# A change to a kernel

A Trainium2 kernel in raw Bass. Each change is traced through the code before it is run; then its result is given, and at the end why.

## The inputs

The reference program's inputs, by name, type and shape:

~~~text
L0_attn_hidden_states: float32 [2, 1024, 256]
L0_attn_Wqkv_w: float32 [4096, 256]
L0_attn_Wqkv_b: float32 [4096]
L0_attn_lambda_q1: float32 [128]
L0_attn_lambda_k1: float32 [128]
L0_attn_lambda_q2: float32 [128]
L0_attn_lambda_k2: float32 [128]
L0_attn_subln_w: float32 [256]
L0_attn_out_w: float32 [256, 2048]
L0_attn_out_b: float32 [256]
L0_ffn_W1: float32 [1024, 256]
L0_ffn_W2: float32 [256, 1024]
L0_ffn_W3: float32 [1024, 256]
L1_attn_Wq: float32 [256, 256]
L1_attn_bq: float32 [256]
L1_attn_Wk: float32 [256, 256]
L1_attn_bk: float32 [256]
L1_attn_Wv: float32 [256, 256]
L1_attn_bv: float32 [256]
L1_attn_Wo: float32 [256, 256]
L1_attn_bo: float32 [256]
L1_ffn_w12: float32 [8, 256, 256]
L1_ffn_w3: float32 [8, 256, 128]
L1_ffn_router_w: float32 [8, 256]
L1_ffn_expert_bias: float32 [8]
L1_ffn_sw1: float32 [1024, 256]
L1_ffn_sw2: float32 [1024, 256]
L1_ffn_sw3: float32 [256, 1024]
~~~

## The kernel

This version passes the check below. Parts that the changes do not touch are left out, as marked.

~~~python
from contextlib import ExitStack
import numpy as np
import concourse.bass as bass
from concourse import mybir
F32 = mybir.dt.float32
F32R = mybir.dt.float32r
BF16 = mybir.dt.bfloat16
ACT = mybir.ActivationFunctionType
ALU = mybir.AluOpType
AX = mybir.AxisListType
P = 128
B, T, HID = 2, 1024, 256
NT = T // P
KC = HID // P
HALF = 512
EPS = 1e-5
D0 = 128
GROUPS0 = 4
HEADS0 = 8
E0 = 2 * D0
LAMBDA_INIT = float(0.8 - 0.6 * np.exp(-0.3 * 1))
SCALE0 = float(D0 ** -0.5)
PROJ0 = 2 * D0 + 2 * 2 * D0 + E0
UNITS0 = 12
SPLIT_STEPS = (4, 5, 7, 12)
V_STEPS = 4
STEPS0 = 2 * NT
HEADS1, D1 = 16, 16
GROUPS1 = 4
SLOT1 = 64
PIECES1 = 12
MAX_ROW = 32
SCALE1 = float(D1 ** -0.5)
CH_F0, CH_SHARED, CH_ROUTED = 8, 8, 8
EXPERTS = 8
CHUNKS = CH_F0 + CH_SHARED + CH_ROUTED
QUAD = 4
FFN_COLS = 2 * KC * P + HID
def build(nc, d):
    with ExitStack() as ctx:
        program(nc, d, ctx)
def program(nc, d, ctx):
    def sem(name):
        return ctx.enter_context(nc.semaphore(name))
    def sb(name, shape, dt=F32, scope=ctx):
        return scope.enter_context(nc.sbuf_tensor(name, shape, dt))
    ps = [ctx.enter_context(nc.psum_tensor(f"ps{i}", [P, 2 * HALF], F32)) for i in range(4)]
    ring = [ps[0][:, 0:HALF], ps[0][:, HALF:], ps[1][:, 0:HALF], ps[1][:, HALF:]]
    xt_bank = [ps[2][:, 0:HALF], ps[2][:, HALF:], ps[3][:, 0:HALF], ps[3][:, HALF:]]
    X = sb("X", [P, NT, HID])
    XT_h = sb("XT_h", [P, KC, T], F32R)
    XT_l = sb("XT_l", [P, KC, T], F32R)
# ... lines 53 to 56 left out
    subln = sb("subln", [P, KC])
# ... lines 58 to 67 left out
    bva = sb("bva", [P, E0])
# ... lines 69 to 84 left out
    with ExitStack() as s:
        O = sb("O", [P, NT, 4, E0], F32, s)
# ... lines 87 to 93 left out
        V_h = sb("V_h", [P, NT, E0], F32R, s)
        V_l = sb("V_l", [P, NT, E0], F32R, s)
# ... lines 96 to 104 left out
        Wo_raw = sb("Wo_raw", [P, 4, HID], F32, s)
        Wo_h = sb("Wo_h", [P, 4, HID], F32R, s)
        Wo_l = sb("Wo_l", [P, 4, HID], F32R, s)
# ... lines 108 to 121 left out
    QS = sb("QS", [P, 4, T], F32R, s)
    nmax1_cols = sb("nmax1_cols", [P, NT, P], F32R, s)
    with ExitStack() as s:
# ... lines 125 to 132 left out
        LG = Hf[0]
# ... lines 134 to 142 left out
    with ExitStack() as s:
# ... lines 144 to 150 left out
        KS = sb("KS", [P, 2, T], F32R, s)
        PT = sb("PT", [P, PIECES1, HALF], F32, s)
# ... lines 153 to 164 left out
    wo_in = sem("wo_in")
# ... lines 166 to 191 left out
    pj_mm = sem("pj_mm")
    pj_hi = sem("pj_hi")
    pj_dve = sem("pj_dve")
    v_hi = sem("v_hi")
    v_lo = sem("v_lo")
# ... lines 197 to 209 left out
    wo_scaled = sem("wo_scaled")
    wo_hi = sem("wo_hi")
    wo_lo = sem("wo_lo")
# ... lines 213 to 219 left out
    y_mm = sem("y_mm")
# ... lines 221 to 276 left out
    y1_mm = sem("y1_mm")
    def pass3(pe, out, a_h, a_l, b_h, b_l, start, stop, **kw):
        nc.tensor.matmul(out, a_h, b_h, start=start, stop=False, **kw)
        nc.tensor.matmul(out, a_h, b_l, start=False, stop=False, **kw)
        return nc.tensor.matmul(out, a_l, b_h, start=False, stop=stop, **kw)
    def tile(i, n=P):
        return slice(i * n, (i + 1) * n)
    def key_span(i):
        w = (i + 1) * P
        return [(a, min(max(w, a + 2 * P), a + HALF)) for a in range(0, w, HALF)]
    def tail0(last):
        u = [("u", i) for i in range(0 if last else UNITS0)]
        return [("t", STEPS0 - 2), *u[0:2], ("v", STEPS0 - 3), *u[2:4], ("t", STEPS0 - 1), ("v", STEPS0 - 2),
                *u[4:8], ("v", STEPS0 - 1), *u[8:]]
    def out0(s, late):
        t = 2 * (s - NT) + 1
        if s == NT - 1:
            return [("t", 0)] if late else []
        if not NT <= s < NT + NT // 2:
            return []
        return [("t", i) for i in (t + late,) if i < NT] + [("y", t - 1 + late)]
    def slot1(j, last):
        order = """t0 a0 uk0 t1 a1 uq0 t2 a2 zk0 t3 a3 zq0 n1 o0 uk1 t4 a4 t5 a5 uq1 v0 zk1 c0 t6 a6 zq1 n0 t7 a7
                   t8 a8 t9 a9 v1 t10 t11 a10 a11 v2 c1""".split()
        tokens = [(x.rstrip("0123456789"), int(x.lstrip("abcdefghijklmnopqrstuvwxyz"))) for x in order]
        dropped = set()
        if last and j == 3:
            dropped |= {("a", k) for k in range(PIECES1)} | {("n", 0)}
        if j % 2 == 1 or (last and j == 2):
            dropped |= {(k, h) for k in ("uk", "uq", "zk", "zq") for h in range(2)}
        if j == 0:
            dropped |= {("o", 0)}
        return [t for t in tokens if t not in dropped] + ([("end", 0)] if j == 3 else [])
# ... lines 310 to 312 left out
    def quads(eng, n, body):
        if n > 2:
            with eng.Fori(0, n - 1) as q:
                body(q, False)
        else:
            body(0, False)
        body(n - 1, True)
    def a_piece(k):
        i, a = (k, 0) if k < 4 else (4 + (k - 4) // 2, (k - 4) % 2 * HALF)
        z = min((i + 1) * P, a + HALF)
        return i, a, z, max(z, a + 2 * P)
    def t_piece(k):
        kb = k % 4 + (4 if k >= 8 else 0)
        half = 0 if k < 4 else HALF
        return kb, max(half, kb * P), half + HALF
    LN_B = 4 * NT
    UNITS_IT = UNITS0 + NT
    R_B = 20
    CONSTS = 9
    block = ctx.enter_context(nc.Block())
    @block.sync
    def _(sp):
        def load_wa(g):
            sp.dma_start(Wa_raw[:], d["wa"][g]).then_inc(wa_in, 16)
        def load_ba(g):
            sp.dma_start(ba[:], d["ba"][g]).then_inc(ba_in, 16)
            sp.dma_start(bva[:], d["bva"][g].partition_broadcast(P)).then_inc(ba_in, 16)
        def load_wb(g):
            sp.dma_start(Wb_raw[:], d["wb"][g]).then_inc(wb_in, 16)
        def load_bb(g):
            sp.dma_start(bb[:], d["bb"][g]).then_inc(bb_in, 16)
            sp.dma_start(alibi[:], d["alibi"][g]).then_inc(bb_in, 16)
        def load_chunk(b, c, j, down):
            cc = b * CHUNKS + c
            sp.wait_ge(fw_lo, cc + 1)
            sp.dma_start(Fw_raw[j % 2][:, 0:2 * KC * P], d["fa"][c]).then_inc(fw_in[j % 2], 16)
            sp.dma_start(Fw_raw[j % 2][:, 2 * KC * P:], down).then_inc(fw_in[j % 2], 16)
        def load_x(b):
            sp.dma_start(Xn[:], d["x"][b].rearrange("(t p) n -> p t n", p=P)).then_inc(x_in, 16)
# ... lines 352 to 409 left out
    def _(pe):
# ... lines 411 to 423 left out
        def wait_xt(b, k):
            pe.wait_ge(xt_lo, LN_B // 2 * b + 4 * k + 4)
        def project0(it, u):
            if u == 0:
                pe.wait_ge(wa_lo, 4 * it + 4)
            if u < UNITS0:
                if u >= 4:
                    pe.wait_ge(pj_dve, UNITS_IT * it + u - 3)
                w, n = tile(u // 2), tile(u % 2, HALF)
                for c in range(KC):
                    mm = pass3(pe, ring[u % 4], Wa_h[:, c, w], Wa_l[:, c, w], XT_h[:, c, n], XT_l[:, c, n],
                               c == 0, c == KC - 1)
            else:
                t, w = u - UNITS0, slice(UNITS0 // 2 * P, PROJ0)
                if t >= 2:
                    pe.wait_ge(pj_dve, UNITS_IT * it + u - 1)
                for c in range(KC):
                    mm = pass3(pe, ring[u % 2 * 2 + 1][:, 0:E0], XT_h[:, c, tile(t)], XT_l[:, c, tile(t)],
                               Wa_h[:, c, w], Wa_l[:, c, w], c == 0, c == KC - 1)
            mm.then_inc(pj_mm, 1)
        def out_transpose(it, t):
            pe.wait_ge(on_done, NT * it + t + 1)
            if t >= 1:
                pe.wait_ge(ot_lo, NT * it + t)
            for c in range(4):
                mm = nc.tensor.transpose(ps[3][:, HALF + c * P:HALF + (c + 1) * P], On[t % 2][:, c // 2, tile(c % 2)],
                                         ident[:])
            mm.then_inc(ot_ps, 1)
        def out_product(it, t):
            if t == 0:
                pe.wait_ge(wo_lo, it + 2)
            pe.wait_ge(ot_lo, NT * it + t + 1)
            for c in range(4):
                mm = pass3(pe, ring[t % 2 * 2 + 1][:, 0:HID], OT_h[t % 2][:, c, :], OT_l[t % 2][:, c, :], Wo_h[:, c, :],
                           Wo_l[:, c, :], c == 0, c == 3)
            mm.then_inc(y_mm, 1)
        def attn0_group(b, g, out, last):
            it = b * GROUPS0 + g
            def project_out(s, late):
                for kind, t in out0(s, late) if out else ():
                    if kind == "t":
                        out_transpose(it - 1, t)
                    else:
                        if t >= 2:
                            pe.wait_ge(y_added, 3 * NT * b + NT * (g - 1) + t - 1)
                        out_product(it - 1, t)
            def scores(n):
                h, i = n // NT, n % NT
                if out and n == NT + NT // 2:
                    pe.wait_ge(y_added, 3 * NT * b + NT * g)
                if n == 0:
                    pe.wait_ge(pj_dve, UNITS_IT * it + UNITS0)
                if n == V_STEPS:
                    pe.wait_ge(pj_dve, UNITS_IT * it + UNITS_IT)
                for m in range(2):
                    if n >= 1:
                        pe.wait_ge(exp_done[m], STEPS0 * it + n)
                    for a, z in key_span(i):
                        mm = pass3(pe, ps[m][:, a:z], Q_h[:, h, m, tile(i)], Q_l[:, h, m, tile(i)],
                                   K_h[:, m, a:z], K_l[:, m, a:z], True, True)
                    mm = nc.tensor.matmul(ps[m][:, tile(i)], ident_bf[:], mask_bf[:],
                                          start=False, stop=True, skip_group_check=True)
                    mm.then_inc(s_ready[m], 1)
            def weigh_values(n):
                i = n % NT
                if n < NT:
                    pe.wait_ge(v_lo, NT * it + n + 1)
                pe.wait_ge(pt_lo, STEPS0 * it + n + 1)
                if n >= 1:
                    pe.wait_ge(o_done, STEPS0 * it + n)
                for kb in range(i + 1):
                    mm = pass3(pe, ps[3][:, 0:E0], PT_h[n % 2][:, tile(kb)], PT_l[n % 2][:, tile(kb)], V_h[:, kb, :], V_l[:, kb, :],
                               kb == 0, kb == i)
                mm.then_inc(pv_done, 1)
            def transpose_p(n):
                pe.wait_ge(p_ready, STEPS0 * it + n + 1)
                if n >= 1:
                    pe.wait_ge(pt_lo, STEPS0 * it + n)
                for kb in range(n % NT + 1):
                    mm = nc.tensor.transpose(ps[2][:, tile(kb)], E1[n % 2][:, tile(kb)], ident[:])
                mm.then_inc(pt_ps, 1)
            for s in range(STEPS0):
                if s >= 2:
                    transpose_p(s - 2)
                scores(s)
                if s < V_STEPS:
                    project0(it, UNITS0 + 2 * s)
                    project0(it, UNITS0 + 2 * s + 1)
                project_out(s, 0)
                if s >= 3:
                    weigh_values(s - 3)
                project_out(s, 1)
            for kind, n in tail0(last):
                if kind == "u":
                    if n % 2 == 0 and n < 4:
                        pe.wait_ge(exp_done[n // 2], STEPS0 * it + STEPS0)
                    project0(it + 1, n)
                elif kind == "t":
                    transpose_p(n)
                else:
                    weigh_values(n)
        def attn0_out(b):
            it = b * GROUPS0 + GROUPS0 - 1
            out_transpose(it, 0)
            for t in range(NT):
                if t + 1 < NT:
                    out_transpose(it, t + 1)
                if t >= 2:
                    pe.wait_ge(z_done, LN_B * b + t - 1)
                out_product(it, t)
        def gate_up(b, c, j):
            cc = b * CHUNKS + c
            pe.wait_ge(fw_lo, cc + 3)
            for h in range(2):
                pe.wait_ge(gu_used, 2 * cc + h + 1)
                for k, ready in ((0, gate_mm), (1, up_mm)):
                    for kc in range(KC):
                        w, n = tile(k * KC + kc), tile(h, HALF)
                        mm = pass3(pe, ps[2 + h][:, tile(k, HALF)], Fw_h[j][:, w], Fw_l[j][:, w],
                                   XT_h[:, kc, n], XT_l[:, kc, n], kc == 0, kc == KC - 1)
                    mm.then_inc(ready, 1)
        def down(b, c, j):
            cc = b * CHUNKS + c
            w = slice(2 * KC * P, FFN_COLS)
            for t in range(NT):
                if t % 4 == 0:
                    pe.wait_ge(h_lo, 2 * cc + t // 4 + 5)
                mm = pass3(pe, ring[t // 2][:, tile(t % 2, HID)], H_h[j % 2][:, tile(t)], H_l[j % 2][:, tile(t)],
                           Fw_h[j][:, w], Fw_l[j][:, w], False, True, skip_group_check=True)
                if t in (1, 3, 5):
                    mm.then_inc(y_bank, 1)
            mm.then_inc(down_mm, 1)
        def ffn(b, layer, c0, chunks):
            def body(q, last):
                for j in range(QUAD):
                    c = q * QUAD + (c0 + j)
                    if not (last and j == QUAD - 1):
                        gate_up(b, c + 1, (j + 1) % QUAD)
                    if j == 0:
                        pe.wait_ge(y_zero, 2 * b + layer + 1)
                    down(b, c, j)
# ... lines 565 to 571 left out
        def values1(b, t):
            if t == 0:
                pe.wait_ge(wv_lo, b + 1)
                wait_xt(b, 2)
            if t >= 2:
                pe.wait_ge(v1_done, NT * b + t - 1)
            for c in range(KC):
                mm = pass3(pe, ring[2 + t % 2][:, 0:HID], XT_h[:, c, tile(t)], XT_l[:, c, tile(t)], Wv_h[:, 0, c, :],
                           Wv_l[:, 0, c, :], c == 0, c == KC - 1)
            mm.then_inc(v1_mm, 1)
# ... lines 582 to 595 left out
        def score_piece(H, j, k):
            if k == 0 and j % 2 == 0:
                pe.wait_ge(ks_done, H + 3)
                pe.wait_ge(qs_done, H + 3)
            pe.wait_ge(a_used, PIECES1 * H + k + 1)
            i, a, z, scored = a_piece(k)
            bank = ps[0][:, tile(k % 2, HALF)]
            mm = nc.tensor.matmul(bank[:, 0:scored - a], QS[:, j, tile(i)], KS[:, j // 2, a:scored], start=True, stop=True)
            if z == (i + 1) * P:
                mm = nc.tensor.matmul(bank[:, z - P - a:z - a], ident_bf[:], mask_bf[:], start=False, stop=True,
                                      skip_group_check=True)
            mm.then_inc(a_ready, 1)
        def max_rows(H, h):
            pe.wait_ge(nm_lo, 2 * H + h + 1)
            for i in range(4):
                mm = nc.tensor.transpose(ps[3][:, tile(i)], nmax1_cols[:, 4 * h + i, :].bitcast(F32), ident[:])
            mm.then_inc(nt_ps, 1)
        def attn1_group(b, g, last):
            it = b * GROUPS1 + g
            def score_piece_t(H, j, k):
                if k in (0, 4):
                    pe.wait_ge(n_done, 2 * H + (2 if k else 1))
                pe.wait_ge(t_used, PIECES1 * H + k + 1)
                kb, a, z = t_piece(k)
                bank, base = ps[1][:, tile(k % 2, HALF)], z - HALF
                n = min(a, z - 2 * P)
                mm = nc.tensor.matmul(bank[:, n - base:], KS[:, j // 2, tile(kb)], QS[:, j, n:z], start=True, stop=True)
                if a == kb * P:
                    mm = nc.tensor.matmul(bank[:, a - base:a - base + P], mask_bf[:], ident_bf[:], start=False, stop=True,
                                          skip_group_check=True)
                mm.then_inc(t_ready, 1)
            def weigh_values(H, j, rd):
                pe.wait_ge(t_used, PIECES1 * H + 4 * rd + 4 + 2)
                if rd == 0:
                    pe.wait_ge(vs_done, H + 1)
                if rd < 2:
                    pe.wait_ge(ots_done[rd], H + 1)
                for c in range(4):
                    kb, a, z = t_piece(4 * rd + c)
                    mm = nc.tensor.matmul(ps[2][32 * c:32 * c + 32, a:z], Vs[:, kb, j, :],
                                          PT[:, 4 * rd + c, a - (z - HALF):], start=rd < 2, stop=True,
                                          skip_group_check=rd == 2, tile_position=(0, 32 * c))
                mm.then_inc(pv1_done, 1)
            def output(H, pieces):
                pe.wait_ge(uk_full, pieces)
                for h in range(2):
                    pe.wait_ge(ots_done[h], H + 2)
                for t in range(NT):
                    mm = nc.tensor.matmul(ps[3][:, HALF + t * 32:HALF + t * 32 + 32], OTs[:, tile(t)], isum[:],
                                          start=True, stop=True)
                mm.then_inc(o_ps, 1)
            for j in range(4):
                H = it * 4 + j
# ... lines 649 to 739 left out
    def _(act):
        def x_parts(b, k):
            for j in range(NT // 2):
                act.wait_ge(xt_ps, LN_B // 2 * b + 4 * k + j + 1)
                nc.scalar.activation(XT_h[:, :, tile(j, 2 * P)], xt_bank[j].rearrange("p (c n) -> p c n", c=KC),
                                     ACT.Copy).then_inc(xt_hi, 1)
        def ln_sqrt(b, k):
            for h in range(2):
                act.wait_ge(ln_ag, LN_B * b + NT * k + 4 * h + 4)
                nc.scalar.activation(sd[:, tile(h, 4)], mv[:, tile(h, 4), 1], ACT.Sqrt, bias=eps_col[:]).then_inc(ln_sd, 1)
        def split_wa(it, i):
            if i == 0:
                act.wait_ge(wa_in, 16 * it + 16)
                q = slice(2 * D0, UNITS0 // 2 * D0)
                nc.scalar.mul(Wa_raw[:, :, q], Wa_raw[:, :, q], SCALE0).then_inc(wa_scaled, 1)
                act.wait_ge(wa_scaled, it + 1)
            part = (slice(None), i // 2, tile(i % 2, PROJ0 // 2))
            nc.scalar.copy(Wa_h[part], Wa_raw[part]).then_inc(wa_hi, 1)
        def scale_ba(it):
            act.wait_ge(ba_in, 32 * it + 32)
            nc.scalar.mul(ba[:, 2:6], ba[:, 2:6], SCALE0).then_inc(ba_scaled, 1)
            act.wait_ge(ba_scaled, it + 1)
        def take0(it, u):
            if u < UNITS0:
                act.wait_ge(pj_mm, UNITS_IT * it + u + 1)
                dst = K_h[:, u // 2, tile(u % 2, HALF)] if u < 4 else \
                    Q_h[:, (u - 4) // 4, (u - 4) // 2 % 2, tile(u % 2, HALF)]
                nc.scalar.activation(dst, ring[u % 4], ACT.Identity, bias=ba[:, u // 2:u // 2 + 1]).then_inc(pj_hi, 1)
        def out_root(it):
            act.wait_ge(or_var, it + 1)
            nc.scalar.activation(orms[:, 1], orms[:, 0], ACT.Sqrt).then_inc(or_act, 1)
        def out_high(it, t):
            if t >= 2:
                act.wait_ge(y_mm, NT * it + t - 1)
            act.wait_ge(ot_ps, NT * it + t + 1)
            nc.scalar.copy(OT_h[t % 2][:], ps[3][:, HALF:].rearrange("p (c n) -> p c n", c=4)).then_inc(ot_hi, 1)
        def attn0_group(b, g, out, last):
            it = b * GROUPS0 + g
            def project_out(s, late):
                for kind, t in out0(s, late) if out else ():
                    if kind == "t":
                        out_high(it - 1, t)
            def high(n):
                w = (n % NT + 1) * P
                act.wait_ge(pt_ps, STEPS0 * it + n + 1)
                if n >= 2:
                    act.wait_ge(pv_done, STEPS0 * it + n - 1)
                nc.scalar.copy(PT_h[n % 2][:, 0:w], ps[2][:, 0:w]).then_inc(pt_hi, 1)
            def squares(n):
                act.wait_ge(o_done, STEPS0 * it + n + 1)
                act.wait_ge(sq_done, STEPS0 * it + n + 1)
                nc.scalar.activation(sq_junk[:].unsqueeze(1), O[:, n % NT, bass.ds(g % 2 * 2 + n // NT, 1), :], ACT.Square,
                                     accum_out=ssq[:, bass.ds(g % 2 * STEPS0 + n, 1)]).then_inc(sq_done, 1)
            for s in range(STEPS0):
                if s >= 2:
                    high(s - 2)
                w = (s % NT + 1) * P
                for m, e in ((0, E1[s % 2]), (1, E2[s % 2])):
                    if m == 1:
                        project_out(s, 0)
                    act.wait_ge(nmax_ready[m], STEPS0 * it + s + 1)
                    nc.scalar.activation(e[:, 0:w], ps[m][:, 0:w], ACT.Exp, bias=nmax[:, s % 4, m:m + 1],
                                         accum_out=lsum[:, s % 4, m:m + 1]).then_inc(exp_done[m], 1)
                if s < V_STEPS:
                    for t in (2 * s, 2 * s + 1):
                        act.wait_ge(pj_dve, UNITS_IT * it + UNITS0 + t + 1)
                        nc.scalar.copy(V_h[:, t, :], O[:, t, bass.ds(g % 2 * 2 + 1, 1), :]).then_inc(v_hi, 1)
                if s >= 4:
                    squares(s - 4)
                if out and s == NT - 2:
                    out_root(it - 1)
                project_out(s, 1)
                if s in SPLIT_STEPS:
                    split_wa(it + 1, SPLIT_STEPS.index(s))
                if s == STEPS0 - 1:
                    scale_ba(it + 1)
                if s == NT + NT // 2 + 1:
                    if out:
                        act.wait_ge(y_mm, NT * it)
                    act.wait_ge(wo_scaled, KC * it + KC)
                    nc.scalar.copy(Wo_h[:], Wo_raw[:]).then_inc(wo_hi, 1)
            for kind, n in tail0(last):
                if kind == "u":
                    take0(it + 1, n)
                elif kind == "t":
                    high(n)
                else:
                    squares(n - 1)
            squares(STEPS0 - 1)
        def attn0_out(b):
            it = b * GROUPS0 + GROUPS0 - 1
            out_root(it)
            for t in range(NT):
                out_high(it, t)
        def ffn_split(b, c, j):
            cc = b * CHUNKS + c
            act.wait_ge(fw_in[j % 2], b * (CHUNKS * 16) + (c + (2 - j % 2)) * 16)
            nc.scalar.copy(Fw_h[j][:], Fw_raw[j % 2][:]).then_inc(fw_hi, 1)
        def ffn(b, c0, chunks, routed_from):
            def body(q, last, routed=False):
                for j in range(QUAD):
# ... lines 841 to 845 left out
                    for h in range(2):
# ... lines 847 to 851 left out
                        else:
                            act.wait_ge(gu_used, 2 * cc + h + 3)
                        nc.scalar.copy(H_h[j % 2][:, tile(h, HALF)], Hf[j % 2][:, tile(h, HALF)]).then_inc(h_hi, 1)
            ffn_split(b, c0, 0)
            if routed_from is None:
# ... lines 857 to 862 left out
        def split_wb(it):
            act.wait_ge(wb_in, 16 * it + 16)
            nc.scalar.copy(Wb_h[:], Wb_raw[:]).then_inc(wb_hi, 1)
        def stack1(kind, p, h, it):
            done = 4 * it + 2 * p + h
            if kind == "uq":
                act.wait_ge(bb_in, 32 * it + 32)
                act.wait_ge(u_mm, 2 * done + 2)
                act.wait_ge(qs_done, done + 1)
                nc.scalar.activation(st_q[:], ps[3][:, 0:HALF], ACT.Identity, bias=bb[:, p:p + 1]).then_inc(uq_full, 1)
                act.wait_ge(uq_full, done + 1)
                nc.scalar.mul(neg_q[:], st_q[:], bsel[:, 0:1]).then_inc(uq_neg, 1)
            elif kind == "zk":
                act.wait_ge(uk_full, done + 1)
                nc.scalar.mul(neg_k[:], st_k[:], bsel[:, 1:2]).then_inc(uk_neg, 1)
        def max_rows(H, j, h):
            rows = slice(j % 2 * SLOT1 + MAX_ROW, j % 2 * SLOT1 + MAX_ROW + 2)
            act.wait_ge(nt_ps, 2 * H + h + 1)
            nc.scalar.copy(QS[rows, j, tile(h, HALF)], ps[3][rows, 0:HALF]).then_inc(n_done, 1)
        def attn1_group(b, g, last):
            it = b * GROUPS1 + g
            for j in range(4):
                H = it * 4 + j
# ... lines 886 to 903 left out
        def attn1_out(b):
            for j in range(NT // 2):
                act.wait_ge(o1t_ps, 4 * b + j + 1)
                nc.scalar.copy(O1T_h[:, :, tile(j, 2 * P)],
                               xt_bank[j].rearrange("p (c n) -> p c n", c=KC)).then_inc(o1t_hi, 1)
        def router(b):
            act.wait_ge(rw_in, 16 * b + 16)
            nc.scalar.copy(Rw_h[:], Rw_raw[:]).then_inc(rw_hi, 1)
            act.wait_ge(lg_t, b + 1)
            nc.scalar.activation(ta[:], ps[1][:].rearrange("p (t n) -> p t n", t=NT)[:, :, 0:EXPERTS], ACT.Exp,
                                 scale=-1.0).then_inc(sig_exp, 1)
# ... lines 915 to 955 left out
    def _(dve):
        def x_parts(b, k):
            for j in range(NT // 2):
                dve.wait_ge(xt_hi, LN_B // 2 * b + 4 * k + j + 1)
                n = tile(j, 2 * P)
                nc.vector.tensor_tensor(XT_l[:, :, n], xt_bank[j].rearrange("p (c n) -> p c n", c=KC),
                                        XT_h[:, :, n].bitcast(F32), ALU.subtract).then_inc(xt_lo, 1)
        def residual(b, k, t, y):
            nc.vector.tensor_tensor(X[:, t, :], y, X[:, t, :], ALU.add).then_inc(z_done, 1)
        def stats(b, k, t):
            dve.wait_ge(z_done, LN_B * b + NT * k + t + 1)
            nc.vector.bn_stats(st[:, t, :], X[:, t, :]).then_inc(ln_st, 1)
        def moments(b, k, h):
            dve.wait_ge(ln_st, LN_B * b + NT * k + 4 * h + 4)
            dve.nop(nofuse=True)
            for t in range(4 * h, 4 * h + 4):
                nc.vector.bn_aggr(mv[:, t, :], st[:, t, :]).then_inc(ln_ag, 1)
        def layernorm(b, k, h):
            n = 8 * b + 2 * k + h + 1
            dve.wait_ge(ln_sd, n)
            nc.vector.reciprocal(rstd[:, tile(h, 4)], sd[:, tile(h, 4)]).then_inc(ln_rs, 1)
            dve.wait_ge(ln_rs, n)
            for t in range(4 * h, 4 * h + 4):
                nc.vector.tensor_scalar(X[:, t, :], X[:, t, :], mv[:, t, 0:1], rstd[:, t:t + 1], ALU.subtract,
                                        ALU.mult).then_inc(ln_done, 1)
# ... lines 981 to 993 left out
        def take0(it, u):
            h, l = (K_h, K_l) if u < 4 else (Q_h, Q_l)
            at = (slice(None), u // 2) if u < 4 else (slice(None), (u - 4) // 4, (u - 4) // 2 % 2)
            at += (tile(u % 2, HALF),)
            dve.wait_ge(pj_hi, UNITS0 * it + u + 1)
            nc.vector.scalar_tensor_tensor(out=l[at], in0=ring[u % 4], scalar=ba[:, u // 2:u // 2 + 1],
                                           in1=h[at].bitcast(F32), op0=ALU.add,
                                           op1=ALU.subtract).then_inc(pj_dve, 1)
        def out_mean(it, g):
            dve.wait_ge(sq_done, STEPS0 * it + STEPS0 + 1)
            nc.vector.tensor_scalar(orms[:, 0], ssq[:, bass.ds(g % 2 * STEPS0, STEPS0)], 1.0 / E0, EPS, ALU.mult,
                                    ALU.add).then_inc(or_var, 1)
        def out_rstd(it):
            dve.wait_ge(or_act, it + 1)
            nc.vector.reciprocal(orstd[:], orms[:, 1]).then_inc(or_done, 1)
            dve.wait_ge(or_done, it + 1)
        def out_normalise(it, g, t):
            if t >= 2:
                dve.wait_ge(ot_ps, NT * it + t - 1)
            for h in range(2):
                ins = nc.vector.tensor_scalar(On[t % 2][:, h:h + 1, :], O[:, t, bass.ds(g % 2 * 2 + h, 1), :],
                                              orstd[:, h * NT + t:h * NT + t + 1], None, ALU.mult)
            ins.then_inc(on_done, 1)
        def out_low(it, t):
            dve.wait_ge(ot_hi, NT * it + t + 1)
            nc.vector.tensor_tensor(OT_l[t % 2][:], ps[3][:, HALF:].rearrange("p (c n) -> p c n", c=4),
                                    OT_h[t % 2][:].bitcast(F32), ALU.subtract).then_inc(ot_lo, 1)
        def attn0_group(b, g, out, last):
            it = b * GROUPS0 + g
            def project_out(s, late):
                for kind, t in out0(s, late) if out else ():
                    if kind == "t":
                        out_low(it - 1, t)
                        if 1 <= t < NT - 1:
                            out_normalise(it - 1, g + 1, t + 1)
                    else:
                        dve.wait_ge(y_mm, NT * (it - 1) + t + 1)
                        nc.vector.tensor_tensor(X[:, t, :], ring[t % 2 * 2 + 1][:, 0:HID], X[:, t, :],
                                                ALU.add).then_inc(y_added, 1)
            def mix(n):
                dve.wait_ge(exp_done[1], STEPS0 * it + n + 1)
                nc.vector.reciprocal(rsum[:, n % 8, :], lsum[:, n % 4, :]).then_inc(rsum_ready, 1)
                dve.wait_ge(rsum_ready, STEPS0 * it + n + 1)
                nc.vector.scalar_tensor_tensor(out=mixc[:, n % 4:n % 4 + 1], in0=rsum[:, n % 8, 1:2],
                                               scalar=lsum[:, n % 4, 0:1], in1=neglam[:], op0=ALU.mult,
                                               op1=ALU.mult).then_inc(mix_ready, 1)
            def low(n):
                w = (n % NT + 1) * P
                dve.wait_ge(pt_hi, STEPS0 * it + n + 1)
                nc.vector.tensor_tensor(PT_l[n % 2][:, 0:w], ps[2][:, 0:w], PT_h[n % 2][:, 0:w].bitcast(F32),
                                        ALU.subtract).then_inc(pt_lo, 1)
            def output(n):
                dve.wait_ge(pv_done, STEPS0 * it + n + 1)
                nc.vector.tensor_scalar(O[:, n % NT, bass.ds(g % 2 * 2 + n // NT, 1), :],
                                        ps[3][:, 0:E0].unsqueeze(1), rsum[:, n % 8, 0:1], None,
                                        ALU.mult).then_inc(o_done, 1)
            for s in range(STEPS0):
                if s >= 1:
                    mix(s - 1)
                if out and s == NT - 1:
                    dve.wait_ge(xb_done, 2 * b + 1)
                    out_rstd(it - 1)
                    for t in range(2):
                        out_normalise(it - 1, g + 1, t)
                if s >= 2:
                    low(s - 2)
                for m in range(2):
                    dve.wait_ge(s_ready[m], STEPS0 * it + s + 1)
                    nc.vector.tensor_reduce(nmax[:, s % 4, m:m + 1], ps[m][:, 0:(s % NT + 1) * P], AX.X, ALU.max,
                                            negate=True).then_inc(nmax_ready[m], 1)
                if s < V_STEPS:
                    for t in (2 * s, 2 * s + 1):
                        dve.wait_ge(pj_mm, UNITS_IT * it + UNITS0 + t + 1)
                        nc.vector.tensor_tensor(O[:, t, bass.ds(g % 2 * 2 + 1, 1), :],
                                                ring[t % 2 * 2 + 1][:, 0:E0].unsqueeze(1), bva[:].unsqueeze(1),
                                                ALU.add).then_inc(pj_dve, 1)
                project_out(s, 0)
                if s >= 3:
                    output(s - 3)
                if out and s == NT // 2:
                    out_mean(it - 1, g + 1)
                project_out(s, 1)
            mix(STEPS0 - 1)
            for kind, n in tail0(last):
                if kind == "u":
                    take0(it + 1, n)
                elif kind == "t":
                    low(n)
                else:
                    output(n)
        def attn0_out(b):
            it, g = b * GROUPS0 + GROUPS0 - 1, GROUPS0 - 1
            out_mean(it, g)
            out_rstd(it)
            for t in range(2):
                out_normalise(it, g, t)
            out_low(it, 0)
            def next_tile(t):
                if t + 1 < NT:
                    out_low(it, t + 1)
                if t + 2 < NT:
                    out_normalise(it, g, t + 2)
                dve.wait_ge(y_mm, NT * it + t + 1)
            add_norm(b, 0, next_tile, lambda t: ring[t % 2 * 2 + 1][:, 0:HID])
        def ffn(b, layer, c0, chunks, routed):
# ... lines 1099 to 1104 left out
            with dve.Fori(0, chunks // QUAD) as q:
                for j in range(QUAD):
                    c = q * QUAD + (c0 + j)
                    cc = b * CHUNKS + c
                    for h in range(2):
# ... lines 1110 to 1113 left out
                        nc.vector.tensor_tensor(Hf[j % 2][:, n], ps[2 + h][:, HALF:], silu_g[h][:],
                                                ALU.mult).then_inc(gu_used, 1)
                        if routed:
                            dve.wait_ge(gu_used, 2 * cc + h + 3)
                            dve.wait_ge(comb_in, EXPERTS * 16 * b + EXPERTS * 16)
                            nc.vector.tensor_tensor(Hf[j % 2][:, n], Hf[j % 2][:, n],
                                                    comb_bc[:, bass.ds(q * QUAD + j, 1), tile(h, 4)]
                                                    .rearrange("p e t n -> p (e t n)"), ALU.mult).then_inc(hm_done, 1)
        def ffn_out(b, k, c_end):
            def bank(t):
                if t < 6:
                    dve.wait_ge(y_bank, 3 * CHUNKS * b + 3 * c_end - 2 + t // 2)
                else:
                    dve.wait_ge(down_mm, b * CHUNKS + c_end + 2)
            add_norm(b, k, bank, lambda t: ring[t // 2][:, tile(t % 2, HID)])
        def stack1(kind, p, h, it):
            done, n = 4 * it + 2 * p + h, tile(h, HALF)
            if kind == "uk":
# ... lines 1132 to 1134 left out
                nc.vector.scalar_tensor_tensor(out=st_k[:], in0=ps[3][:, HALF:], scalar=bb[:, 2 + p:3 + p],
                                               in1=alibi[:, p, n], op0=ALU.add, op1=ALU.add).then_inc(uk_full, 1)
            elif kind == "zq":
                dve.wait_ge(uq_neg, done + 1)
# ... lines 1139 to 1161 left out
        def attn1_group(b, g, last):
            it = b * GROUPS1 + g
            def output(H, j):
                o = ps[3][:, HALF:HALF + NT * 32].rearrange("p (t e) -> p t e", t=NT)
                dve.wait_ge(o_ps, H + 1)
                nc.vector.reciprocal(rsum1[:], o[:, :, D1]).then_inc(rs1_done, 1)
                dve.wait_ge(rs1_done, H + 1)
                nc.vector.tensor_tensor(O1[:, :, bass.ds(g * 4 * D1 + j * D1, D1)], o[:, :, 0:D1],
                                        rsum1[:].unsqueeze(2).to_broadcast([P, NT, D1]), ALU.mult).then_inc(o1_done, 1)
            for j in range(4):
                H = it * 4 + j
# ... lines 1173 to 1184 left out
        def attn1_out(b):
            for j in range(NT // 2):
                dve.wait_ge(o1t_hi, 4 * b + j + 1)
                n = tile(j, 2 * P)
                nc.vector.tensor_tensor(O1T_l[:, :, n], xt_bank[j].rearrange("p (c n) -> p c n", c=KC),
                                        O1T_h[:, :, n].bitcast(F32), ALU.subtract).then_inc(o1t_lo, 1)
            dve.wait_ge(xb_done, 2 * b + 2)
            add_norm(b, 2, lambda t: dve.wait_ge(y1_mm, NT * b + t // 2 * 2 + 2),
                     lambda t: ring[t // 2][:, tile(t % 2, HID)])
# ... lines 1194 to 1199 left out
            def then(ins):
                done[0] += 1
                ins.then_inc(rt_dve, 1)
                dve.wait_ge(rt_dve, R_B * b + done[0])
            def over_e(a):
                return a[:].unsqueeze(2).to_broadcast([P, NT, EXPERTS])
            def over_t(a):
                return a[:].unsqueeze(1).to_broadcast([P, NT, EXPERTS])
            def pick_first_best(vals, tmp, dst):
                then(nc.vector.tensor_reduce(tm[:], vals, AX.X, ALU.max))
                then(nc.vector.tensor_tensor(tmp, vals, over_e(tm), ALU.is_equal))
                then(nc.vector.tensor_tensor(tmp, tmp, over_t(first), ALU.mult))
                then(nc.vector.tensor_reduce(tm[:], tmp, AX.X, ALU.max))
                then(nc.vector.tensor_tensor(dst, tmp, over_e(tm), ALU.is_equal))
# ... lines 1214 to 1231 left out
        for n, h in enumerate((1, 2, 4)):
            v, o = (a[:].rearrange("p (g r h) n -> p g r (h n)", r=2, h=h) for a in (src, dst))
            nc.vector.tensor_tensor(o[:, :, 0], v[:, :, 0], v[:, :, 1], ALU.add).then_inc(pre_dve, 1)
            nc.vector.tensor_tensor(o[:, :, 1], v[:, :, 0], v[:, :, 1], ALU.subtract).then_inc(pre_dve, 1)
            dve.wait_ge(pre_dve, 2 + 2 * n)
# ... lines 1237 to 1251 left out
        nc.vector.scalar_tensor_tensor(out=neglam[:], in0=lam_exp[:, 1:2], scalar=-LAMBDA_INIT, in1=lam_exp[:, 0:1],
                                       op0=ALU.add, op1=ALU.subtract).then_inc(pre_dve, 1)
        dve.wait_ge(pre_dve, 14)
        with dve.Fori(0, B) as b:
# ... lines 1256 to 1269 left out
            for kind, n in FIRST1:
                if kind in ("uk", "zq"):
                    stack1(kind, 0, n, b * GROUPS1)
                elif kind == "V":
                    dve.wait_ge(v1_mm, NT * b + n + 1)
                    nc.vector.tensor_tensor(V1[:, n, :], ring[2 + n % 2][:, 0:HID], rows_bc[:, 2, :],
                                            ALU.add).then_inc(v1_done, 1)
                    if n == 0:
                        nc.vector.memset(ps[2][:, 0:HALF], 0.0).then_inc(o_zero, 1)
# ... lines 1279 to 1290 left out
    def _(pool):
        def low(dst, full, high):
            return nc.gpsimd.tensor_tensor(dst, full, high.bitcast(F32), ALU.subtract)
        def split_wa(it, i):
            pool.wait_ge(wa_hi, 4 * it + i + 1)
            part = (slice(None), i // 2, tile(i % 2, PROJ0 // 2))
            low(Wa_l[part], Wa_raw[part], Wa_h[part]).then_inc(wa_lo, 1)
        def attn0_group(b, g):
            it = b * GROUPS0 + g
            for n in range(STEPS0):
                if n < V_STEPS:
                    for t in (2 * n, 2 * n + 1):
                        pool.wait_ge(v_hi, NT * it + t + 1)
                        low(V_l[:, t, :].unsqueeze(1), O[:, t, bass.ds(g % 2 * 2 + 1, 1), :],
                            V_h[:, t, :].unsqueeze(1)).then_inc(v_lo, 1)
                w = (n % NT + 1) * P
                e1, e2 = E1[n % 2][:, 0:w], E2[n % 2][:, 0:w]
                pool.wait_ge(mix_ready, STEPS0 * it + n + 1)
                pool.nop(nofuse=True)
                nc.gpsimd.tensor_scalar(e2, e2, mixc[:, n % 4:n % 4 + 1], 1.0, ALU.mult,
                                        ALU.mult).then_inc(mix_scaled, 1)
                pool.wait_ge(mix_scaled, STEPS0 * it + n + 1)
                nc.gpsimd.tensor_tensor(e1, e1, e2, ALU.add).then_inc(p_ready, 1)
                if n in SPLIT_STEPS:
                    split_wa(it + 1, SPLIT_STEPS.index(n))
                if n == NT + NT // 2:
                    pool.wait_ge(wo_in, 16 * it + 16)
                    pool.nop(nofuse=True)
                    for c in range(KC):
                        w = Wo_raw[:].rearrange("p (h c) n -> p c h n", c=KC)[:, c]
                        nc.gpsimd.tensor_scalar(w, w, subln[:, c:c + 1], 1.0, ALU.mult, ALU.mult).then_inc(wo_scaled, 1)
                if n == NT + NT // 2 + 1:
                    pool.wait_ge(wo_hi, it + 1)
                    low(Wo_l[:], Wo_raw[:], Wo_h[:]).then_inc(wo_lo, 1)
        def add_bias(src, row):
            nc.gpsimd.tensor_tensor(X[:], src[:], rows_bc[:, row, :].unsqueeze(1).to_broadcast([P, NT, HID]),
                                    ALU.add).then_inc(xb_done, 1)
        def ffn(b, c0, chunks):
            def split(c, j):
                pool.wait_ge(fw_hi, b * CHUNKS + c + 1)
                low(Fw_l[j][:], Fw_raw[j % 2][:], Fw_h[j][:]).then_inc(fw_lo, 1)
            def body(q, last):
                for j in range(QUAD):
                    c = q * QUAD + (c0 + j)
                    if not (last and j == QUAD - 1):
                        split(c + 1, (j + 1) % QUAD)
                    for h in range(2):
                        n = tile(h, HALF)
                        pool.wait_ge(h_hi, 2 * (b * CHUNKS + c) + h + 1)
                        low(H_l[j % 2][:, n], Hf[j % 2][:, n], H_h[j % 2][:, n]).then_inc(h_lo, 1)
                    if c0 == 0 and c < len(fills):
                        nc.gpsimd.memset(*fills[c]).then_inc(qs_zero, 1)
            fills = [(QS[:, j].bitcast(F32), 0.0) for j in range(4)] + [(nmax1_cols[:].bitcast(F32), 0.0), (Vs[:], 1.0)]
            split(c0, 0)
            quads(pool, chunks // QUAD, body)
        def split_wb(it):
            pool.wait_ge(wb_hi, it + 1)
            low(Wb_l[:], Wb_raw[:], Wb_h[:]).then_inc(wb_lo, 1)
        def stack1(p, h, it):
            pool.wait_ge(uk_neg, 4 * it + 2 * p + h + 1)
            nc.gpsimd.tensor_tensor(KS[:, p, tile(h, HALF)], st_k[:], neg_k[:].bitcast(F32), ALU.add).then_inc(ks_done, 1)
        def head_values(j, col):
            pool.nop(nofuse=True)
            nc.gpsimd.tensor_copy(Vs[:, :, j, 0:D1], V1[:, :, bass.ds(col, D1)]).then_inc(vs_done, 1)
        def attn1_group(b, g):
            it = b * GROUPS1 + g
            for j in range(4):
                if j == 1:
                    split_wb(it + 1)
                for kind, n in slot1(j, False):
                    if kind == "zk":
                        stack1(1 if j == 0 else 0, n, it + (0 if j == 0 else 1))
                pool.wait_ge(pv1_done, 3 * (it * 4 + j) + 3 + 3)
                head_values(j, (g + 1) * 4 * D1 + j * D1)
# ... lines 1365 to 1378 left out
        with pool.Fori(0, B) as b:
# ... lines 1380 to 1386 left out
            pool.wait_ge(wv_hi, b + 1)
            low(Wv_l[:], Wv_raw[:], Wv_h[:]).then_inc(wv_lo, 1)
            split_wb(b * GROUPS1)
            for h in range(2):
# ... lines 1391 to 1405 left out
def kernel(**inputs):
# ... lines 1407 to 1410 left out
    def rows(w):
        return w.T.reshape(-1, P, w.shape[0]).transpose(1, 0, 2)
    w, bias = a["L0_attn_Wqkv_w"], a["L0_attn_Wqkv_b"]
    nq, nk = 2 * HEADS0 * D0, 2 * GROUPS0 * D0
    wa, ba, bva = [], [], []
# ... lines 1416 to 1450 left out
    def chunks(gate, up):
        return [np.concatenate([rows(g).reshape(P, -1), rows(u).reshape(P, -1)], axis=1)
                for g, u in zip(gate.reshape(-1, P, HID), up.reshape(-1, P, HID))]
# ... lines 1454 to 1462 left out
    arrays = {
# ... lines 1464 to 1472 left out
        "isum": np.tile(np.eye(32, dtype=f32), (4, 1)),
# ... lines 1474 to 1481 left out
    d = {k[3:]: nc.dram_tensor(k, v.shape, F32, kind="ExternalInput").ap() for k, v in arrays.items()}
    d["out"] = nc.dram_tensor("out", (B, T, HID), F32, kind="ExternalOutput").ap()
    d["w2s"] = nc.dram_tensor("w2s", (CH_F0, P, HID), F32, kind="Internal").ap()
    d["combs"] = nc.dram_tensor("combs", (NT * EXPERTS, P), F32, kind="Internal").ap()
# ... lines 1486 to 1489 left out
~~~

## The check

Each version is built for the chip and then run in the instruction-level simulator with its race detector on. The run must end, and the outputs must be finite and agree with the reference within bounds. A version can fail by a data race, a semaphore race, a deadlock, NaN or inf, wrong values, a read of memory that it has not written, or a refusal by the build. The simulator fills memory that was never written with NaN and refuses most reads of bytes that still belong to an earlier tile.

## Change 1, to the kernel above

~~~diff
--- before.py
+++ after.py
@@ -22,8 +22,7 @@
 SCALE0 = float(D0 ** -0.5)
 PROJ0 = 2 * D0 + 2 * 2 * D0 + E0
 UNITS0 = 12
-SPLIT_STEPS = (4, 5, 7, 12)
-V_STEPS = 4
+SPLIT_STEPS = (8, 9, 10, 11)
 STEPS0 = 2 * NT
 HEADS1, D1 = 16, 16
 GROUPS1 = 4
@@ -284,14 +283,18 @@
     def key_span(i):
         w = (i + 1) * P
         return [(a, min(max(w, a + 2 * P), a + HALF)) for a in range(0, w, HALF)]
+    def v_tiles(s):
+        return (2 * s, 2 * s + 1) if s < 2 else (s + 2,) if s + 2 < NT else ()
+    def v_bank(t):
+        return ps[3 - t % 2][:, HALF:HALF + E0]
     def tail0(last):
         u = [("u", i) for i in range(0 if last else UNITS0)]
         return [("t", STEPS0 - 2), *u[0:2], ("v", STEPS0 - 3), *u[2:4], ("t", STEPS0 - 1), ("v", STEPS0 - 2),
-                *u[4:8], ("v", STEPS0 - 1), *u[8:]]
+                *u[4:], ("v", STEPS0 - 1)]
     def out0(s, late):
         t = 2 * (s - NT) + 1
         if s == NT - 1:
-            return [("t", 0)] if late else []
+            return [] if late else [("t", 0)]
         if not NT <= s < NT + NT // 2:
             return []
         return [("t", i) for i in (t + late,) if i < NT] + [("y", t - 1 + late)]
@@ -438,7 +441,7 @@
                 if t >= 2:
                     pe.wait_ge(pj_dve, UNITS_IT * it + u - 1)
                 for c in range(KC):
-                    mm = pass3(pe, ring[u % 2 * 2 + 1][:, 0:E0], XT_h[:, c, tile(t)], XT_l[:, c, tile(t)],
+                    mm = pass3(pe, v_bank(t), XT_h[:, c, tile(t)], XT_l[:, c, tile(t)],
                                Wa_h[:, c, w], Wa_l[:, c, w], c == 0, c == KC - 1)
             mm.then_inc(pj_mm, 1)
         def out_transpose(it, t):
@@ -473,8 +476,6 @@
                     pe.wait_ge(y_added, 3 * NT * b + NT * g)
                 if n == 0:
                     pe.wait_ge(pj_dve, UNITS_IT * it + UNITS0)
-                if n == V_STEPS:
-                    pe.wait_ge(pj_dve, UNITS_IT * it + UNITS_IT)
                 for m in range(2):
                     if n >= 1:
                         pe.wait_ge(exp_done[m], STEPS0 * it + n)
@@ -499,19 +500,23 @@
                 pe.wait_ge(p_ready, STEPS0 * it + n + 1)
                 if n >= 1:
                     pe.wait_ge(pt_lo, STEPS0 * it + n)
+                if n == NT // 2:
+                    pe.wait_ge(pj_dve, UNITS_IT * it + UNITS_IT)
                 for kb in range(n % NT + 1):
                     mm = nc.tensor.transpose(ps[2][:, tile(kb)], E1[n % 2][:, tile(kb)], ident[:])
                 mm.then_inc(pt_ps, 1)
             for s in range(STEPS0):
                 if s >= 2:
                     transpose_p(s - 2)
-                scores(s)
-                if s < V_STEPS:
-                    project0(it, UNITS0 + 2 * s)
-                    project0(it, UNITS0 + 2 * s + 1)
+                if s != NT:
+                    scores(s)
+                for t in v_tiles(s):
+                    project0(it, UNITS0 + t)
                 project_out(s, 0)
                 if s >= 3:
                     weigh_values(s - 3)
+                if s == NT:
+                    scores(s)
                 project_out(s, 1)
             for kind, n in tail0(last):
                 if kind == "u":
@@ -794,36 +799,37 @@
                 if s >= 2:
                     high(s - 2)
                 w = (s % NT + 1) * P
+                if s == NT:
+                    project_out(s, 0)
                 for m, e in ((0, E1[s % 2]), (1, E2[s % 2])):
-                    if m == 1:
+                    if m == 1 and s != NT:
                         project_out(s, 0)
                     act.wait_ge(nmax_ready[m], STEPS0 * it + s + 1)
                     nc.scalar.activation(e[:, 0:w], ps[m][:, 0:w], ACT.Exp, bias=nmax[:, s % 4, m:m + 1],
                                          accum_out=lsum[:, s % 4, m:m + 1]).then_inc(exp_done[m], 1)
-                if s < V_STEPS:
-                    for t in (2 * s, 2 * s + 1):
-                        act.wait_ge(pj_dve, UNITS_IT * it + UNITS0 + t + 1)
-                        nc.scalar.copy(V_h[:, t, :], O[:, t, bass.ds(g % 2 * 2 + 1, 1), :]).then_inc(v_hi, 1)
+                for t in v_tiles(s):
+                    act.wait_ge(pj_dve, UNITS_IT * it + UNITS0 + t + 1)
+                    nc.scalar.copy(V_h[:, t, :], O[:, t, bass.ds(g % 2 * 2 + 1, 1), :]).then_inc(v_hi, 1)
                 if s >= 4:
                     squares(s - 4)
-                if out and s == NT - 2:
+                if out and s == NT - 3:
                     out_root(it - 1)
                 project_out(s, 1)
                 if s in SPLIT_STEPS:
                     split_wa(it + 1, SPLIT_STEPS.index(s))
                 if s == STEPS0 - 1:
                     scale_ba(it + 1)
-                if s == NT + NT // 2 + 1:
-                    if out:
-                        act.wait_ge(y_mm, NT * it)
-                    act.wait_ge(wo_scaled, KC * it + KC)
-                    nc.scalar.copy(Wo_h[:], Wo_raw[:]).then_inc(wo_hi, 1)
             for kind, n in tail0(last):
                 if kind == "u":
                     take0(it + 1, n)
                 elif kind == "t":
                     high(n)
                 else:
+                    if n == STEPS0 - 2:
+                        if out:
+                            act.wait_ge(y_mm, NT * it)
+                        act.wait_ge(wo_scaled, KC * it + KC)
+                        nc.scalar.copy(Wo_h[:], Wo_raw[:]).then_inc(wo_hi, 1)
                     squares(n - 1)
             squares(STEPS0 - 1)
         def attn0_out(b):
@@ -1050,26 +1056,28 @@
             for s in range(STEPS0):
                 if s >= 1:
                     mix(s - 1)
-                if out and s == NT - 1:
+                if out and s == NT - 2:
                     dve.wait_ge(xb_done, 2 * b + 1)
                     out_rstd(it - 1)
                     for t in range(2):
                         out_normalise(it - 1, g + 1, t)
                 if s >= 2:
                     low(s - 2)
+                if s == NT:
+                    project_out(s, 0)
+                    output(s - 3)
                 for m in range(2):
                     dve.wait_ge(s_ready[m], STEPS0 * it + s + 1)
                     nc.vector.tensor_reduce(nmax[:, s % 4, m:m + 1], ps[m][:, 0:(s % NT + 1) * P], AX.X, ALU.max,
                                             negate=True).then_inc(nmax_ready[m], 1)
-                if s < V_STEPS:
-                    for t in (2 * s, 2 * s + 1):
-                        dve.wait_ge(pj_mm, UNITS_IT * it + UNITS0 + t + 1)
-                        nc.vector.tensor_tensor(O[:, t, bass.ds(g % 2 * 2 + 1, 1), :],
-                                                ring[t % 2 * 2 + 1][:, 0:E0].unsqueeze(1), bva[:].unsqueeze(1),
-                                                ALU.add).then_inc(pj_dve, 1)
-                project_out(s, 0)
-                if s >= 3:
-                    output(s - 3)
+                for t in v_tiles(s):
+                    dve.wait_ge(pj_mm, UNITS_IT * it + UNITS0 + t + 1)
+                    nc.vector.tensor_tensor(O[:, t, bass.ds(g % 2 * 2 + 1, 1), :], v_bank(t).unsqueeze(1),
+                                            bva[:].unsqueeze(1), ALU.add).then_inc(pj_dve, 1)
+                if s != NT:
+                    project_out(s, 0)
+                    if s >= 3:
+                        output(s - 3)
                 if out and s == NT // 2:
                     out_mean(it - 1, g + 1)
                 project_out(s, 1)
@@ -1298,11 +1306,10 @@
         def attn0_group(b, g):
             it = b * GROUPS0 + g
             for n in range(STEPS0):
-                if n < V_STEPS:
-                    for t in (2 * n, 2 * n + 1):
-                        pool.wait_ge(v_hi, NT * it + t + 1)
-                        low(V_l[:, t, :].unsqueeze(1), O[:, t, bass.ds(g % 2 * 2 + 1, 1), :],
-                            V_h[:, t, :].unsqueeze(1)).then_inc(v_lo, 1)
+                for t in v_tiles(n):
+                    pool.wait_ge(v_hi, NT * it + t + 1)
+                    low(V_l[:, t, :].unsqueeze(1), O[:, t, bass.ds(g % 2 * 2 + 1, 1), :],
+                        V_h[:, t, :].unsqueeze(1)).then_inc(v_lo, 1)
                 w = (n % NT + 1) * P
                 e1, e2 = E1[n % 2][:, 0:w], E2[n % 2][:, 0:w]
                 pool.wait_ge(mix_ready, STEPS0 * it + n + 1)
@@ -1313,15 +1320,13 @@
                 nc.gpsimd.tensor_tensor(e1, e1, e2, ALU.add).then_inc(p_ready, 1)
                 if n in SPLIT_STEPS:
                     split_wa(it + 1, SPLIT_STEPS.index(n))
-                if n == NT + NT // 2:
-                    pool.wait_ge(wo_in, 16 * it + 16)
-                    pool.nop(nofuse=True)
-                    for c in range(KC):
-                        w = Wo_raw[:].rearrange("p (h c) n -> p c h n", c=KC)[:, c]
-                        nc.gpsimd.tensor_scalar(w, w, subln[:, c:c + 1], 1.0, ALU.mult, ALU.mult).then_inc(wo_scaled, 1)
-                if n == NT + NT // 2 + 1:
-                    pool.wait_ge(wo_hi, it + 1)
-                    low(Wo_l[:], Wo_raw[:], Wo_h[:]).then_inc(wo_lo, 1)
+            pool.wait_ge(wo_in, 16 * it + 16)
+            pool.nop(nofuse=True)
+            for c in range(KC):
+                w = Wo_raw[:].rearrange("p (h c) n -> p c h n", c=KC)[:, c]
+                nc.gpsimd.tensor_scalar(w, w, subln[:, c:c + 1], 1.0, ALU.mult, ALU.mult).then_inc(wo_scaled, 1)
+            pool.wait_ge(wo_hi, it + 1)
+            low(Wo_l[:], Wo_raw[:], Wo_h[:]).then_inc(wo_lo, 1)
         def add_bias(src, row):
             nc.gpsimd.tensor_tensor(X[:], src[:], rows_bc[:, row, :].unsqueeze(1).to_broadcast([P, NT, HID]),
                                     ALU.add).then_inc(xb_done, 1)
~~~

### Trace

**Step 1. Inventory, in diff order.**
- Constants: `SPLIT_STEPS` goes from (4,5,7,12) to (8,9,10,11), and `V_STEPS` is removed.
- `v_tiles(s)`: 0→(0,1), 1→(2,3), 2→4, 3→5, 4→6, 5→7, then none. `v_bank(t)`: even tiles use ps3 high, odd tiles ps2 high.
- `tail0`: units 4..11 now precede `("v", 15)`. `out0`: `("t",0)` moves from late to early at s=7.
- PE: V goes to `v_bank`; the `pj_dve` wait moves from `scores(4)` to `transpose_p(4)`; at s=8 `scores` follows `project_out(8,0)` and `weigh_values(5)`.
- ACT: `project_out(8,0)` precedes both exps; V copies follow `v_tiles`; `out_root` moves to s=5; the Wo_h copy moves to the tail at n=14.
- DVE: rstd and first normalises move to s=6; at s=8 `project_out` and `output(5)` precede the reduces; V adds read `v_bank`.
- Pool: V_l follows `v_tiles`; Wo scaling and Wo_l move after the step loop.

**Step 2. Does the new V schedule keep counts and order?**
Tiles 0..7 each appear once, in order, on all four engines, so `pj_mm`, `pj_dve`, `v_hi` and `v_lo` still get 8 from the V tiles per group. PE waits `pj_dve >= UNITS_IT*it + u - 1` for t>=2. For t=2 this is 13, so tile 0 is taken. For t=4 it is 15 (tiles 0..2), and for t=7 it is 18 (tiles 0..5). Tile t reuses the bank of t-2, so each reuse is covered. `weigh_values(n)` runs at s=n+3 and needs tile n. Tile 4 comes at s=2 and its use at s=7, tile 7 at s=5 and s=10. No wait points forward.

**Step 3. Does ps2 high collide with the P transposes?**
`transpose_p(n)` writes ps2 high only when n%8 >= 4. Transposes 0..3 run at s=2..5 in ps2 low, and ACT `high` and DVE `low` read 512 columns or fewer. Transpose 4, at s=6, first waits `pj_dve >= UNITS_IT*it + UNITS_IT`, so tile 7 has been read. From the other side, tile 1 of the next group follows transpose 15. `weigh_values(15)` waited for `pt_lo` at 16*it+16, and `low(15)` itself waited for `pt_hi`. Both readers are finished.

**Step 4. ps3 high against the output transposes.**
The first user after V is `out_transpose(it-1,0)` at s=7, behind the wait of transpose 4. The last user is transpose 7 at s=11, followed there by `out_product(7)`, which waits `ot_lo` for tile 7. `weigh_values` stays in ps3 low. For g=0 the previous user is the XT bank set. Projection reads XT_l, whose `xt_lo` increments come from the instructions reading those banks. The line that waits before unit 0 of the first group is not printed.

**Step 5. Was the removed wait in `scores(4)` needed?**
It protected ps0 high and ps1 high while V lived there. V has left, so `scores(4)` is guarded by `exp_done` alone, whose last readers of ps[m] are reduce and exp.

**Step 6. At s=8, does `out_product(0)` overwrite scores still being read?**
It writes ring[1], ps0 high, which `scores(7)` filled and which `scores(8)`'s `exp_done[0]` wait used to protect. That wait now comes later. What remains is `ot_lo >= NT*(it-1)+1`. At s=7 ACT runs exp m=0, then `project_out(7,0)` with `out_high(0)`, then exp m=1. `ot_hi` therefore follows exp0(7), DVE `out_low(0)` waits for it, and PE waits for `ot_lo`. The DVE reduce precedes exp0 through `nmax_ready[0]`. The link exp0 → `out_high` is ACT queue order. The Trainium skill's PSUM page calls that queue strict FIFO, but elsewhere it warns that same-engine read-after-write is unsafe without a semaphore, so issue order alone needs more support. Here exp0's read must be finished when the completion of a later ACT instruction is observed. `mix` needs the same kind of completion order: it reads both columns of lsum after `exp_done[1]` only. That is evidence that the checker accepts it, and two full semaphore hops follow. `out_product(1)` uses ps1 high and comes after `scores(8)`, which waits `exp_done[1]`. Ordered, with the `out0` move to early supplying the link.

**Step 7. Trip s=8 for deadlock.**
PE: transpose 6, out-transpose 1 (`on_done` from DVE s=6, `ot_lo` from s=7), product 0, weigh 5, scores 8, out-transpose 2, product 1. ACT: `high(6)`, `out_high(1)`, exps, `squares(4)`, `out_high(2)`, `split_wa(it + 1, 0)`. DVE: `mix(7)`, `low(6)`, `out_low(1)`, `out_normalise(2)`, y 0, `output(5)`, reduces, `out_low(2)`, `out_normalise(3)`, y 1. All three orders match. `if s != NT` prevents a second `output(5)`. Without `out`, only that output moves on DVE. Scores 8..11 reach at most column 511, apart from the products' banks, and scores 12 wait for `y_added`.

**Step 8. Statistics moved a step earlier.**
`out_mean` is DVE s=4; `out_root` is ACT s=5; `out_rstd` is DVE s=6. ACT at s=5 needs reduces 5, tile 7 from DVE s=5 and `output(1)` from s=4, all before DVE s=6. On[0] and On[1] were last read by transposes that `out_low` of the previous output had observed. `xb_done >= 2*b+1` is asked one step sooner. The Pool caller lines are partly left out, but the printed group body of Pool never increments it.

**Step 9. Wa split at 8..11.**
Wa_h is read by the V projections up to s=5. ACT at s=8 has waited `pt_ps` for transpose 6, issued after them; the skill gives matmuls program-order completion. Pool follows `wa_hi`. Four parts still bring `wa_lo` to 4*(it+1)+4 before next unit 0.

**Step 10. Wo in the tail: a cycle?**
Pool finishes n=15, which needs `mix(15)`, issued before DVE's tail. It scales Wo_raw twice, reaching KC*it+KC. ACT reaches `("v",14)` after `high(15)`, copies Wo_h, and Pool makes Wo_l. All eight products of it-1 lie at s<=11, so `y_mm >= NT*it` holds and protects Wo_h and Wo_l. `out_product(it,0)` still waits `wo_lo >= it+2`; the extra one requires an unseen initial increment. The loads on sync are left out. Had a load needed by `scale_ba(it+1)` been queued behind this group's `wo_lo`, s=15 would block, but no printed line shows that.

**Step 11. Tail with units before `("v",15)`.**
PE, ACT and DVE walk one list. Unit 4 waits for take 0, unit 11 for take 7, all earlier in that list. `weigh_values(15)` waits `o_done` from `output(14)`, earlier too. Next V_h writes follow tile matmuls issued after weigh 15. With `last`, both v14 and v15 remain, so the Wo copy happens.

**Step 12. Operand legality.**
`v_bank(t).unsqueeze(1)` is one fp32 PSUM input of 256 columns, bva is in SBUF, and the matmul output fits one bank. Pool touches only SBUF.

**Step 13. Weighing.**
No printed line yields a fault. The riskiest new access is product 0 into ps0 high, closed by `pe.wait_ge(ot_lo, NT * it + t + 1)` together with ACT's exp0-before-`out_high(0)` order. The residual risk is the unseen sync queue after the Wo move. The forecast is a pass.

Verdict before the run: it passes the check (chance of passing: 86 in 100).

### Result

The version passed the check.

## Why change 1 passed

A near version failed with a data race:

~~~text
PsumBankConflict: PSUM bank conflict (core 0): DVE READ(ps3) and the earlier PE WRITE(ps3) both use PSUM bank 7, partitions 0-31, and nothing orders them: the earlier instruction is PE instruction #116 and engine DVE is only synchronized with PE instructions through #110.
Prior Instruction I-594 :  PE Matmult out=[dt.float32@ps3_set+768:[[1024, 128], [1, 256]]] in=[dt.float32r@Wa_h_set+1792:[[2048, 128], [1, 256]], dt.float32r@XT_l_set+1152:[[2048, 128], [1, 128]]] start_tensor_calc=False stop_tensor_calc=True tile_size=(128, 128) tile_position=(0, 0)  update:S[pj_mm]++1
[cut]
~~~

From that version to this one (the hunks that bear on the fault; 4 others are left out):

~~~diff
--- before.py
+++ after.py
@@ -287,5 +287,5 @@
         return (2 * s, 2 * s + 1) if s < 2 else (s + 2,) if s + 2 < NT else ()
     def v_bank(t):
-        return slice(HALF + t % 2 * E0, HALF + (t % 2 + 1) * E0)
+        return ps[3 - t % 2][:, HALF:HALF + E0]
     def tail0(last):
         u = [("u", i) for i in range(0 if last else UNITS0)]
@@ -442,11 +442,9 @@
                     pe.wait_ge(pj_dve, UNITS_IT * it + u - 1)
                 for c in range(KC):
-                    mm = pass3(pe, ps[3][:, v_bank(t)], XT_h[:, c, tile(t)], XT_l[:, c, tile(t)],
+                    mm = pass3(pe, v_bank(t), XT_h[:, c, tile(t)], XT_l[:, c, tile(t)],
                                Wa_h[:, c, w], Wa_l[:, c, w], c == 0, c == KC - 1)
             mm.then_inc(pj_mm, 1)
-        def out_transpose(it, t, v_it=None):
+        def out_transpose(it, t):
             pe.wait_ge(on_done, NT * it + t + 1)
-            if t == 0 and v_it is not None:
-                pe.wait_ge(pj_dve, UNITS_IT * v_it + UNITS_IT)
             if t >= 1:
                 pe.wait_ge(ot_lo, NT * it + t)
@@ -503,4 +501,6 @@
                 if n >= 1:
                     pe.wait_ge(pt_lo, STEPS0 * it + n)
+                if n == NT // 2:
+                    pe.wait_ge(pj_dve, UNITS_IT * it + UNITS_IT)
                 for kb in range(n % NT + 1):
                     mm = nc.tensor.transpose(ps[2][:, tile(kb)], E1[n % 2][:, tile(kb)], ident[:])
@@ -1073,5 +1073,5 @@
                 for t in v_tiles(s):
                     dve.wait_ge(pj_mm, UNITS_IT * it + UNITS0 + t + 1)
-                    nc.vector.tensor_tensor(O[:, t, bass.ds(g % 2 * 2 + 1, 1), :], ps[3][:, v_bank(t)].unsqueeze(1),
+                    nc.vector.tensor_tensor(O[:, t, bass.ds(g % 2 * 2 + 1, 1), :], v_bank(t).unsqueeze(1),
                                             bva[:].unsqueeze(1), ALU.add).then_inc(pj_dve, 1)
                 if s != NT:
~~~

The easiest break is a V tile being read by DVE while PE writes the next one. DVE waits only `pj_mm` for tile t, so tile t+1 may be in flight. `return ps[3 - t % 2][:, HALF:HALF + E0]` puts even tiles in ps3's upper bank and odd tiles in ps2's. Tile t+2 returns to the first bank behind `pe.wait_ge(pj_dve, UNITS_IT * it + u - 1)`.

The near version put both tiles in ps3's upper half, at 512 and 768: disjoint columns of bank 7. Its message names PE #116, writing ps3+768 from XT_l+1152 (c=1, tile 1) with `pj_mm`++. DVE was synchronized through #110. A tile takes 2 × 3 = 6 matmuls, so #110 is likely the end of tile 0 and the DVE instruction likely tile 0's add.

The rule is in the message and the PSUM page: two engines must be ordered per bank and quadrant, not per address. The original kernel was protected by `ring[u % 2 * 2 + 1]`, upper ps0 against upper ps1.

Moving odd tiles to ps2 creates a second risk, the P transposes from n=4 on. The added `if n == NT // 2:` wait on `pj_dve` for all 20 units closes it; no run shows that line removed (not run).

On a chip. No chip run of this version is shown, and a pass in the simulator leaves that open.

The trace in hindsight. The forecast was right. Steps 1 to 3 carry it: two separate upper banks, reuse two tiles later, and the wait before transpose 4. Step 2 tests only reuse of t-2; it never asks about tiles t and t+1, the pair that failed in the near version.

Step 6 is false in "with the `out0` move to early supplying the link": in the old late place, ACT's `out_high(0)` at s=7 follows both exps, so `ot_lo` would order product 0 there too. The order itself holds.

Recounted and right: `pj_dve` 13, 15, 18; product 7 at s=11; unit 11 behind take 7.

Steps 4, 8 and 10 left doubts on unprinted lines (the wait before unit 0, the `xb_done` source, the initial `wo_lo`, the sync queue). The pass settles them for the simulator.

To carry over. When double-buffered matmul outputs move within PSUM, check that the tile being read and the next tile being written lie in different banks or quadrants, not merely different columns, unless a semaphore orders them. Then check the new bank's other users at both ends of the phase.
